# A change to a kernel

A Trainium2 kernel in raw Bass. Each change is traced through the code before it is run; then its result is given, and at the end why.

## The inputs

From the reference program:

~~~python
kernel_name = 'mk_flamingo_gated_d1_seqx_r2_fdb9d1'
~~~

The reference program's inputs, by name, type and shape:

~~~text
x: float32 [2, 1024, 2048]
ctx_4096: float32 [2, 2048, 2048]
g_xattn: float32 [1]
g_ffn: float32 [1]
L0_xattn_x1_scale: float32 [1]
L0_xattn_x1_zp: float32 [1]
L0_xattn_x2_scale: float32 [1]
L0_xattn_x2_zp: float32 [1]
L0_ffn_qweight: int32 [8, 2048, 64]
L0_ffn_lut4: float32 [2048, 16]
L0_ffn_lut8: float32 [2048, 256]
L0_ffn_bias: float32 [2048]
~~~

## The kernel

This version passes the check below. Parts that the changes do not touch are left out, as marked.

~~~python
import numpy as np
import concourse.bass as bass
from concourse import mybir
from contextlib import ExitStack, contextmanager
F32 = mybir.dt.float32
F16 = mybir.dt.float16
I32 = mybir.dt.int32
ALU = mybir.AluOpType
ACT = mybir.ActivationFunctionType
AX = mybir.AxisListType
P = 128
B, S, D = 2, 1024, 2048
KT = D // P
TB = S // P
NT = B * TB
NC = 256
CH = D // NC
PAIRS = TB // 2
KP = KT // 4
OT = D // P
WORDS = D // 32
LEVELS = 16
UI = D // 2
EPS = 1e-5
ROUND = float(2 ** 23)
MID = 128.0
NSCALE = 1024.0
def at(ap, i):
    v = ap[:, bass.ds(i, 1)]
    names = ["x", *(["a", "b", "c", "d", "e"][:len(ap.shape) - 2])]
    if len(names) == 1:
        return v
    return v.rearrange(f"p {' '.join(names)} -> p (x {names[1]}) {' '.join(names[2:])}")
class Steps:
    def __init__(self):
        self.n, self.lead = 0, 0
    def tick(self):
        self.n += 1
        return self.lead + self.n
    @contextmanager
    def loop(self, eng, trips, per):
        n, lead = self.n, self.lead
        with eng.Fori(0, trips) as i:
            self.lead = i * per + lead
            yield i
        assert self.n == n + per, (self.n - n, per)
        self.n, self.lead = n + trips * per, lead
def build(nc, x, ctx, g_xattn, g_ffn, x1_scale, x1_zp, x2_scale, x2_zp, qweight, lut4, lut8, bias, consts, out):
    es = ExitStack()
    with es:
        def sb(name, shape, dt):
            return es.enter_context(nc.sbuf_tensor(name, shape, dt))
        def pb(name, shape, dt):
            return es.enter_context(nc.psum_tensor(name, shape, dt))
        def sem(name):
            return es.enter_context(nc.semaphore(name))
# ... lines 57 to 59 left out
        x1_spill = nc.dram_tensor("x1_spill", [NT, P, D], F32, kind="Internal").ap()
        rows_spill = nc.dram_tensor("rows_spill", [2, D], F32, kind="Internal").ap()
        slots = sb("slots", [P, NT, D], F32)
# ... lines 63 to 65 left out
        def carve(at, kib, dt):
            return work[:, int(at * 256):int((at + kib) * 256)].bitcast(dt)
# ... lines 68 to 70 left out
        rowf = carve(64, 8, F32).rearrange("p (s n) -> p s n", s=2)
        q1b = carve(72, 4, F16).rearrange("p (s n) -> p s n", s=2)
        hl = carve(72, 4, F16).rearrange("p (s h n) -> p s h n", s=2, h=2)
# ... lines 74 to 80 left out
        ysc = carve(68, 4, F32).rearrange("p (s n) -> p s n", s=2)
        xo = carve(64, 4, F32).rearrange("p (s n) -> p s n", s=2)
        par = sb("par", [P, 6], F32)
        S1, Z1, S2, Z2 = range(4)
        der = sb("der", [P, 14], F32)
        RS1, RS2, TX, TF, ALPHA, C1, C2, AC1, AC2, KCC, SS, TFN, CC1, CC2 = range(14)
        flag = sb("flag", [P, 1], I32)
        ident = sb("ident", [P, P], F16)
        st1 = sb("st1", [P, 2, 4, 6], F32)
        st2 = sb("st2", [P, TB, 4, 6], F32)
        mark = sb("mark", [P, 6], F32)
        mv1 = sb("mv1", [P, 2, 2], F32)
        mv = sb("mv", [P, 2, TB, 2], F32)
        ln = sb("ln", [P, 4, TB], F32)
        lq = sb("lq", [P, 2, TB], F32)
        lnx = sb("lnx", [P, 2, TB], F32)
# ... lines 97 to 112 left out
        x_in = [sem(f"x_in{t}") for t in range(TB)]
        xb_in = sem("xb_in")
        ctx_in = [sem(f"ctx_in{j}") for j in range(4)]
        paced, dve_paced = sem("paced"), sem("dve_paced")
        dve_done = sem("dve_done")
# ... lines 118 to 122 left out
        var_ready, root_ready, ln_ready = sem("var_ready"), sem("root_ready"), sem("ln_ready")
        row_scaled = sem("row_scaled")
        q1b_ready = sem("q1b_ready")
        q1_full, n_full, w_full = sem("q1_full"), sem("n_full"), sem("w_full")
        tp_free = sem("tp_free")
        ctx_scaled, q2_ready = sem("ctx_scaled"), sem("q2_ready")
        a_done, x1_added = sem("a_done"), sem("x1_added")
        spilled = sem("spilled")
        n_scaled, hi_ready, hl_ready = sem("n_scaled"), sem("hi_ready"), sem("hl_ready")
        qw_in = sem("qw_in")
        masks_made, unit_ready = sem("masks_made"), sem("unit_ready")
        ro_ready, ro_out, rows_in = sem("ro_ready"), sem("ro_out"), sem("rows_in")
        xo_in = [sem(f"xo_in{s}") for s in range(2)]
        xo_biased = sem("xo_biased")
        f_done, f_free, y_ready = sem("f_done"), sem("f_free"), sem("y_ready")
        out_done = [sem(f"out_done{s}") for s in range(2)]
        PA = CH * PAIRS
        PF = NT // 2
        UC = 2 * NC // P
        Q1 = 2 * TB
        PN = 4 * TB
        block = es.enter_context(nc.Block())
        @block.sync
        def _(sp):
            for n, t in enumerate((x1_scale, x1_zp, x2_scale, x2_zp, g_xattn, g_ffn)):
                sp.dma_start(par[:, n:n + 1], t.partition_broadcast(P)).then_inc(par_in, 16)
            sp.dma_start(lut[:, :, :], lut4.rearrange("(t p) v -> p t v", p=P)).then_inc(lut_in, 16)
            sp.dma_start(bia[:, :], bias.rearrange("(t p) -> p t", p=P), allow_slow_non_contiguous=True).then_inc(lut_in, 16)
            def load_ctx(b, c, first=False):
                for j in range(4):
                    if not first:
                        sp.wait_ge(q2_ready, c * 4 + (4 * b * CH + j - 3))
                    sp.dma_start(ctx_st[:, j], ctx_v[b, :, j * KP:(j + 1) * KP, bass.ds(c * NC, NC)]).then_inc(ctx_in[j], 16)
            for t in range(2):
                sp.dma_start(slots[:, t], x_v[t]).then_inc(x_in[t], 16)
            load_ctx(0, 0, first=True)
            for t in range(2, TB):
                sp.dma_start(slots[:, t], x_v[t]).then_inc(x_in[t], 16)
            load_ctx(0, 1)
            sp.wait_ge(ro_ready, 2)
            for r in range(2):
                sp.dma_start(rows_spill[r].rearrange("(t p) -> p t", p=P), ro[:, r], allow_slow_non_contiguous=True).then_inc(ro_out, 16)
            for c in range(2, CH):
                load_ctx(0, c)
                if c < 2 + PAIRS:
                    k = c - 2
                    if k:
                        sp.wait_ge(xb_in, 16 * k)
                    T = TB + 2 * k
                    sp.dma_start(slots[:, T:T + 2], x_v[T:T + 2].rearrange("t p d -> p t d")).then_inc(xb_in, 16)
            load_ctx(1, 0)
            with sp.Fori(1, CH) as c:
                load_ctx(1, c)
            def load_qw(o, s, n, masks):
                if masks is not None:
                    sp.wait_ge(masks_made, masks)
                    sp.wait_ge(qw_in, n * 16)
                sp.dma_start(at(qw, s), qweight[0:4, bass.ds(o * P, P), :].rearrange("b p w -> p b w")).then_inc(qw_in, 16)
            def load_rows(c, s):
                sp.dma_start(at(rows, s), rows_spill[:, bass.ds(c * NC, NC)].partition_broadcast(P)).then_inc(rows_in, 16)
            def load_x1(c, t, pp):
                sp.dma_start(xo[:, pp].rearrange("p (t n) -> p t n", t=2),
                             x1_spill[bass.ds(t, 2), :, bass.ds(c * NC, NC)].rearrange("t p n -> p t n")).then_inc(xo_in[pp], 16)
            sp.wait_ge(a_done, 2 * PA)
            sp.wait_ge(q2_ready, 2 * 4 * CH)
            sp.dma_start(cst[:, :], consts.partition_broadcast(P)).then_inc(cst_in, 16)
            load_qw(0, 0, 0, None)
            sp.wait_ge(qw_in, 16)
            load_qw(1, 1, 1, None)
            sp.wait_ge(ro_out, 32)
            load_rows(0, 0)
            sp.wait_ge(spilled, 32)
            sp.wait_ge(hl_ready, 2 * PN)
            for pp in range(2):
                load_x1(0, 2 * pp, pp)
            for o in range(2):
                load_qw(2 + o, o, 2 + o, 2 + 2 * o)
            def ffn_chunk(c, s, rows_next=True, codes_next=True, last=False):
                if rows_next:
                    load_rows(c + 1, 1 - s)
                for o in range(2):
                    for h in range(2):
                        for pp in range(2):
                            n = c * PF + (o * 4 + h * 2 + pp)
                            t = o * 8 + h * 4 + pp * 2
                            sp.wait_ge(y_ready, n + 1)
                            sp.dma_start(out_v[bass.ds(t, 2), :, bass.ds(c * NC, NC)].rearrange("t p n -> p t n"),
                                         xo[:, pp].rearrange("p (t n) -> p t n", t=2)).then_inc(out_done[pp], 16)
                            sp.wait_ge(out_done[pp], c * 64 + (o * 32 + h * 16 + 16))
                            if h == 0:
                                load_x1(c, t + 4, pp)
                            elif not last:
                                load_x1(c + o, 8 + 2 * pp - o * 8, pp)
                    if codes_next:
                        load_qw(c * 2 + (o + 4), o, c * 2 + (o + 4), c * 4 + (o * 2 + 6))
# ... lines 218 to 232 left out
        def _(pool):
            pool.memset(ones[:, :], 1.0).then_inc(ones_ready, 1)
            pool.memset(ident[:, :], 0.0).then_inc(ident_zero, 1)
            pool.wait_ge(ident_zero, 1)
            pool.affine_select(out=ident[:, :], in_=ident[:, :], compare_op=ALU.not_equal, fill=1.0, base=0,
                               pattern=[[-1, P]], channel_multiplier=1).then_inc(ident_ready, 1)
            pool.memset(mark[:, 0:2], 0.0).then_inc(ident_ready, 1)
            pool.wait_ge(ident_ready, 2)
            def pace(i=0):
                nc.gpsimd.tensor_tensor(mark[:, i:i + 1], mark[:, 1:2], mark[:, 1:2], ALU.add).then_inc(paced, 1)
            def halves(T, first=False):
                for u in range(4):
                    n = T * 4 + u
                    f = rowf[:, u % 2, 0:512]
                    if first and u < 2:
                        pool.wait_ge(q1_full, 2 * Q1)
                    else:
                        pool.wait_ge(n_full, n - 1)
                    pool.wait_ge(n_scaled, n + 1)
                    pace()
                    nc.gpsimd.tensor_copy(hl[:, u % 2, 0], f).then_inc(hi_ready, 1)
                    pool.wait_ge(hi_ready, n + 1)
                    nc.gpsimd.tensor_tensor(hl[:, u % 2, 1], f, hl[:, u % 2, 0], ALU.subtract).then_inc(hl_ready, 1)
            halves(0, first=True)
            with pool.Fori(1, NT) as T:
                halves(T)
            def bias_chunk(c, s):
                with pool.Fori(0, 4) as q:
                    for pp in range(2):
                        pool.wait_ge(rows_in, c * 16 + 16)
                        pool.wait_ge(xo_in[pp], c * 64 + q * 16 + 16)
                        pace(4 + pp)
                        v = xo[:, pp].rearrange("p (t n) -> p t n", t=2)
                        b = rows[:, bass.ds(s, 1), 1].broadcast_to([P, 2, NC])
                        nc.gpsimd.tensor_tensor(v, v, b, ALU.add).then_inc(xo_biased, 1)
            with pool.Fori(0, 4) as cp:
                with pool.Fori(0, 2) as c2:
                    bias_chunk(cp * 2 + c2, c2)
        @block.scalar
        def _(act):
            act.wait_ge(par_in, 96)
            nc.scalar.activation(der[:, TX:TX + 2], par[:, 4:6], ACT.Tanh).then_inc(tanh_ready, 1)
            def root(n):
                act.wait_ge(var_ready, n)
                nc.scalar.activation(ln[:, 1, :], ln[:, 0, :], ACT.Sqrt).then_inc(root_ready, 1)
            def ctx_piece(j, n):
                act.wait_ge(ctx_in[j], n * 16 + 16)
                v = ctx_st[:, j].rearrange("p k n -> p (k n)")
                nc.scalar.activation(v, v, ACT.Relu, bias=par[:, Z2:Z2 + 1], scale=der[:, RS2:RS2 + 1]).then_inc(ctx_scaled, 1)
            def q1_rows(b):
                act.wait_ge(ln_ready, b + 1)
                def scale(t, h, free):
                    if free is not None:
                        act.wait_ge(q1b_ready, free)
                    nc.scalar.activation(rowf[:, h], at(slots[:, :, h * UI:(h + 1) * UI], t + b * TB), ACT.Relu,
                                         bias=lq[:, 1, bass.ds(t, 1)], scale=lq[:, 0, bass.ds(t, 1)]).then_inc(row_scaled, 1)
                def copy_out(t, h):
                    act.wait_ge(q1_full, t * 2 + (b * Q1 + h + 1))
                    nc.scalar.activation(at(q1T[:, :, h * 8:(h + 1) * 8, :].rearrange("p t k m -> p t (k m)"), t),
                                         tph[:, h], ACT.Copy).then_inc(tp_free, 1)
                for h in range(2):
                    scale(0, h, b * Q1 + h - 1 if b else None)
                if b:
                    act.wait_ge(a_done, PA)
                with act.Fori(1, TB) as t:
                    for h in range(2):
                        scale(t, h, t * 2 + (b * Q1 + h - 1))
                        copy_out(t - 1, h)
                for h in range(2):
                    copy_out(TB - 1, h)
            def n_scale(T, t, u, first=False):
                if first and u < 2:
                    act.wait_ge(q1b_ready, 2 * Q1)
                else:
                    act.wait_ge(hl_ready, T * 4 + (u - 1))
                nc.scalar.activation(rowf[:, u % 2, 0:512], at(slots[:, :, u * 512:(u + 1) * 512], T), ACT.Identity,
                                     bias=lnx[:, 1, bass.ds(t, 1)], scale=lnx[:, 0, bass.ds(t, 1)]).then_inc(n_scaled, 1)
            def n_out(T, u):
                act.wait_ge(n_full, T * 4 + (u + 1))
                nc.scalar.activation(at(nT[:, :, u * 4:(u + 1) * 4].rearrange("p t k h m -> p t (k h m)"), T),
                                     tph[:, u % 2], ACT.Copy).then_inc(tp_free, 1)
            def n_tile(T, t, pieces=None, first=False):
                for u in range(4):
                    if pieces is not None:
                        ctx_piece(u, pieces)
                    n_scale(T, t, u, first)
                    if u:
                        n_out(T, u - 1)
                n_out(T, 3)
            act.wait_ge(der_ready, 1)
            for j in range(4):
                ctx_piece(j, 0)
            root(1)
            q1_rows(0)
            with act.Fori(1, CH + 1) as c:
                for j in range(4):
                    ctx_piece(j, c)
            root(2)
            act.wait_ge(x1_added, PA)
            act.dma_start(x1_spill[0:TB].rearrange("t p d -> p t d"), slots[:, 0:TB]).then_inc(spilled, 16)
            q1_rows(1)
            root(3)
            act.wait_ge(ln_ready, 3)
            act.wait_ge(spilled, 16)
            n_tile(0, 0, pieces=CH + 1, first=True)
            with act.Fori(1, TB - 1) as t:
                n_tile(t, t, pieces=t + (CH + 1))
            n_tile(TB - 1, TB - 1)
            act.wait_ge(x1_added, 2 * PA)
            act.dma_start(x1_spill[TB:NT].rearrange("t p d -> p t d"), slots[:, TB:NT]).then_inc(spilled, 16)
            root(4)
            act.wait_ge(ln_ready, 4)
            act.wait_ge(spilled, 32)
            def w_out(s, o, h, n):
                for v in range(2):
                    act.wait_ge(w_full, n * 2 + (v + 1))
                    k = h * 8 + v * 4
                    dst = wT[:, bass.ds(s, 1), k:k + 4, :, bass.ds(o * P, P)].rearrange("p a k h m -> p (a k) h m")
                    nc.scalar.activation(dst, tph[:, v].rearrange("p (k h m) -> p k h m", k=4, h=2), ACT.Copy).then_inc(tp_free, 1)
            with act.Fori(0, 2) as o:
                for h in range(2):
# ... lines 354 to 357 left out
            def w_chunk(c, s, free):
                if free is not None:
                    act.wait_ge(f_done, free)
                with act.Fori(0, 2) as o:
                    for h in range(2):
                        w_out(s, o, h, c * UC + o * 2 + h)
# ... lines 364 to 368 left out
        def _(dve):
            V = nc.vector
            own = Steps()
            def after(v):
                dve.wait_ge(dve_done, v)
            V.memset(mark[:, 3:4], 0.0).then_inc(dve_done, 1)
            own.tick()
            def pace():
                V.tensor_copy(mark[:, 2:3], mark[:, 3:4]).then_inc(dve_paced, 1)
            def col(i):
                return der[:, i:i + 1]
            dve.wait_ge(par_in, 96)
            V.reciprocal(col(RS1), par[:, S1:S1 + 1]).then_inc(dve_done, 1)
            own.tick()
            V.reciprocal(col(RS2), par[:, S2:S2 + 1]).then_inc(der_ready, 1)
            V.tensor_scalar(col(C1), par[:, Z1:Z1 + 1], -1.0, MID, ALU.mult, ALU.add).then_inc(dve_done, 1)
            own.tick()
            V.tensor_scalar(col(C2), par[:, Z2:Z2 + 1], -1.0, MID, ALU.mult, ALU.add).then_inc(dve_done, 1)
            own.tick()
            V.tensor_tensor(col(SS), par[:, S1:S1 + 1], par[:, S2:S2 + 1], ALU.mult).then_inc(dve_done, 1)
            after(own.tick())
            dve.wait_ge(tanh_ready, 1)
# ... lines 391 to 434 left out
            dve.wait_ge(ro_ready, 2)
            def x_stats(t, T, k):
                for j in range(4):
                    V.bn_stats(st1[:, k, j], at(slots[:, :, j * 512:(j + 1) * 512], T)).then_inc(dve_done, 1)
                    a = own.tick()
                after(a)
                pace()
                V.bn_aggr(mv1[:, k], st1[:, k].rearrange("p a n -> p (a n)")).then_inc(dve_done, 1)
                after(own.tick())
                V.tensor_copy(at(mv[:, 0], t), mv1[:, k]).then_inc(dve_done, 1)
                own.tick()
            def normal(w, n):
                after(own.n)
                V.tensor_scalar(ln[:, 0], mv[:, w, :, 1], EPS, None, ALU.add).then_inc(var_ready, 1)
                dve.wait_ge(root_ready, n)
                V.reciprocal(ln[:, 2], ln[:, 1]).then_inc(dve_done, 1)
                after(own.tick())
                V.tensor_tensor(ln[:, 3], ln[:, 2], ln[:, 2], ALU.mult).then_inc(dve_done, 1)
                after(own.tick())
                V.tensor_tensor(ln[:, 3], ln[:, 3], ln[:, 0], ALU.mult).then_inc(dve_done, 1)
                after(own.tick())
                V.tensor_scalar(ln[:, 3], ln[:, 3], -0.5, 1.5, ALU.mult, ALU.add).then_inc(dve_done, 1)
                after(own.tick())
                V.tensor_tensor(ln[:, 3], ln[:, 3], ln[:, 2], ALU.mult).then_inc(dve_done, 1)
                after(own.tick())
            def normal_q1(n):
                normal(0, n)
                V.tensor_scalar(lq[:, 0], ln[:, 3], col(RS1), None, ALU.mult).then_inc(dve_done, 1)
                after(own.tick())
                V.tensor_tensor(ln[:, 2], mv[:, 0, :, 0], lq[:, 0], ALU.mult).then_inc(dve_done, 1)
                after(own.tick())
                V.tensor_scalar(lq[:, 1], ln[:, 2], -1.0, par[:, Z1:Z1 + 1], ALU.mult, ALU.add).then_inc(ln_ready, 1)
            def normal_n(n):
                after(own.n)
                for t in range(TB):
                    V.bn_aggr(mv[:, 1, t], st2[:, t].rearrange("p a n -> p (a n)")).then_inc(dve_done, 1)
                    own.tick()
                normal(1, n)
                V.tensor_scalar(lnx[:, 0], ln[:, 3], NSCALE, None, ALU.mult).then_inc(dve_done, 1)
                after(own.tick())
                V.tensor_tensor(ln[:, 2], mv[:, 1, :, 0], lnx[:, 0], ALU.mult).then_inc(dve_done, 1)
                after(own.tick())
                V.tensor_scalar(lnx[:, 1], ln[:, 2], -1.0, None, ALU.mult).then_inc(ln_ready, 1)
            def to_integer(dst, v, ready):
                V.tensor_scalar(v, v, 255.0, ROUND, ALU.min, ALU.add).then_inc(dve_done, 1)
                after(own.tick())
                V.tensor_scalar(dst, v, -(ROUND + MID), None, ALU.add).then_inc(ready, 1)
            def q2_piece(j, n, s):
                dve.wait_ge(ctx_scaled, n * 4 + (j + 1))
                to_integer(q2[:, s, j * KP:(j + 1) * KP].rearrange("p k n -> p (k n)"),
                           ctx_st[:, j].rearrange("p k n -> p (k n)"), q2_ready)
            def q1_rows(b):
                def half(t, h, read):
                    n = t * 2 + (b * Q1 + h)
                    dve.wait_ge(row_scaled, n + 1)
                    if read:
                        dve.wait_ge(q1_full, n - 1)
                    to_integer(q1b[:, h], rowf[:, h], q1b_ready)
                    with dve.If(off_mid > 0):
                        dve.wait_ge(q1b_ready, n + 1)
                        V.tensor_reduce(rsum[:, h, bass.ds(t, 1)], q1b[:, h], AX.X, ALU.add).then_inc(row_summed, 1)
                        dve.wait_ge(row_summed, n + 1)
                        pace()
                    dve.end_ifs()
                for h in range(2):
                    half(0, h, read=b > 0)
                with own.loop(dve, TB - 1, 2) as t:
                    for h in range(2):
                        half(t + 1, h, read=True)
                with dve.If(off_mid > 0):
                    V.tensor_tensor(rterm[:, :], rsum[:, 0], rsum[:, 1], ALU.add).then_inc(row_termed, 1)
                    dve.wait_ge(row_termed, 2 * b + 1)
                    V.tensor_scalar(rterm[:, :], rterm[:, :], col(AC2), col(KCC), ALU.mult, ALU.add).then_inc(row_termed, 1)
                    dve.wait_ge(row_termed, 2 * b + 2)
                dve.end_ifs()
            def chunk(b, c, s, pieces, both=None):
                n = c + b * CH
                with dve.If(off_mid > 0):
                    dve.wait_ge(csum_ready, n + 1)
                    for t in range(TB):
                        v = slots[:, b * TB + t, bass.ds(c * NC, NC)]
                        V.scalar_tensor_tensor(v, csum, col(AC1), v, ALU.mult, ALU.add).then_inc(shifted, 1)
                        dve.wait_ge(shifted, n * 16 + (2 * t + 1))
                        V.tensor_scalar(v, v, rterm[:, t:t + 1], None, ALU.add).then_inc(shifted, 1)
                    dve.wait_ge(shifted, n * 16 + 16)
                    pace()
                dve.end_ifs()
                for p in range(PAIRS):
                    if pieces:
                        if p == 0 and not (isinstance(n, int) and n == 0):
                            dve.wait_ge(a_done, n * 4)
                        q2_piece(p, n + 1, 1 - s)
                    dve.wait_ge(a_done, n * 4 + (p + 1))
                    T = b * TB + 2 * p
                    v = slots[:, T:T + 2, bass.ds(c * NC, NC)]
                    V.scalar_tensor_tensor(v, acc[:, p % 2].rearrange("p (t n) -> p t n", t=2), col(ALPHA), v,
                                           ALU.mult, ALU.add).then_inc(x1_added, 1)
                    if both is not None:
                        dve.wait_ge(x1_added, n * 4 + (p + 1))
                        for t in (2 * p, 2 * p + 1):
                            V.bn_stats(at(st2[:, t], both), slots[:, b * TB + t, bass.ds(both * 2 * NC, 2 * NC)]).then_inc(dve_done, 1)
                            own.tick()
            TWO = 2 * PAIRS + 2 * PAIRS
            for t in range(TB):
                dve.wait_ge(x_in[t], 16)
                x_stats(t, t, t % 2)
                if t == 1:
                    for j in range(4):
                        q2_piece(j, 0, 0)
            normal_q1(1)
            q1_rows(0)
            chunk(0, 0, 0, True)
            with own.loop(dve, 3, TWO + 12) as i:
# ... lines 548 to 552 left out
            dve.wait_ge(xb_in, 64)
            for t in (6, 7):
                x_stats(t, TB + t, t % 2)
            chunk(0, CH - 1, 1, True, 3)
            dve.wait_ge(row_scaled, Q1)
            normal_q1(2)
            q1_rows(1)
            normal_n(3)
            chunk(1, 0, 0, True)
            with own.loop(dve, 3, TWO) as i:
                for k in range(2):
                    chunk(1, i * 2 + (k + 1), 1 - k, True, i if k == 0 else None)
            chunk(1, CH - 1, 1, False, 3)
            dve.wait_ge(n_scaled, PN)
            normal_n(4)
            def unit(o, s, h, n, free):
                def codes(b):
                    w = at(qw[:, :, b, h * 32:(h + 1) * 32], s)
                    return w.rearrange("p (w j) -> p w j", j=1).broadcast_to([P, 32, 32])
                def table(v):
                    return cst[:, v * 32:(v + 1) * 32].rearrange("p (a j) -> p a j", a=1).broadcast_to([P, 32, 32])
                def cells(t):
                    return t.rearrange("p (w j) -> p w j", j=32)
                made = {}
                def leaf(i, dst, name):
                    V.tensor_scalar(dst, m0[:, :], at(lutd[:, :, i:i + 1], o), at(lutp[:, :, 2 * i:2 * i + 1], o),
                                    ALU.bitwise_and, ALU.bitwise_xor).then_inc(dve_done, 1)
                    made[name] = own.tick()
                def choose(dst, mask, src, name):
                    V.copy_predicated(dst, mask, src).then_inc(dve_done, 1)
                    made[name] = own.tick()
# ... lines 584 to 601 left out
                leaf(2, t2, "l2")
                choose(r, m13[:, :], t1, "g0")
                leaf(3, t3, "l3")
                yield
                after(made["l3"])
                leaf(4, t1, "l4")
                choose(t2, m13[:, :], t3, "g1")
                after(made["g1"])
                leaf(5, t3, "l5")
                choose(r, m2[:, :], t2, "h0")
# ... lines 612 to 627 left out
            UNIT = 4 + 8 + 6
            def finish(c, m, s, pp):
                dve.wait_ge(rows_in, c * 16 + 16)
                dve.wait_ge(f_done, m + 1)
                V.tensor_tensor(ysc[:, pp].rearrange("p (t n) -> p t n", t=2), acc[:, pp].rearrange("p (t n) -> p t n", t=2),
                                rows[:, bass.ds(s, 1), 0].broadcast_to([P, 2, NC]), ALU.mult).then_inc(f_free, 1)
                dve.wait_ge(xo_biased, m + 1)
                dve.wait_ge(f_free, m + 1)
                V.tensor_tensor(xo[:, pp], xo[:, pp], ysc[:, pp], ALU.add).then_inc(y_ready, 1)
            dve.wait_ge(cst_in, 16)
            for o in range(2):
                dve.wait_ge(qw_in, 16 * (o + 1))
                for h in range(2):
                    n = 2 * o + h
                    for _ in unit(o, o, h, n, 2 * n - 2 if n > 1 else None):
                        pass
            def ffn_chunk(c, s, produce):
                with own.loop(dve, 2, 2 * UNIT if produce else 0) as o:
                    if produce:
                        dve.wait_ge(qw_in, c * 32 + o * 16 + 48)
                    for h in range(2):
                        n = c * UC + o * 2 + (h + UC)
                        m = c * PF + o * 4 + 2 * h
                        if produce:
                            made = unit(c * 2 + o + 2, o, h, n, n * 2 - 2)
                            next(made)
                        finish(c, m, s, 0)
                        if produce:
                            next(made)
                        finish(c, m + 1, s, 1)
            with own.loop(dve, 3, 2 * UC * UNIT) as cp:
                with own.loop(dve, 2, UC * UNIT) as c2:
                    ffn_chunk(cp * 2 + c2, c2, True)
            ffn_chunk(6, 0, True)
            ffn_chunk(7, 1, False)
        @block.tensor
        def _(pe):
            fills = Steps()
            def bank_free(first=False):
                v = fills.tick()
                if not first:
                    pe.wait_ge(tp_free, v - 2)
            def q1_fill(b, t, h, first=False):
                pe.wait_ge(q1b_ready, t * 2 + (b * Q1 + h + 1))
                bank_free(first)
                for k in range(8):
# ... lines 674 to 683 left out
            def w_fill(h, n):
                pe.wait_ge(unit_ready, n + 1)
                words = res[:, h].bitcast(F16).rearrange("p (k m e) -> p e k m", m=P, e=2)
                for v in range(2):
                    bank_free()
                    for k in range(4):
                        for e in range(2):
                            j = 2 * k + e
                            last = nc.tensor.transpose(tph[:, v, j * P:(j + 1) * P], words[:, e, 4 * v + k], ident[:, :])
                    last.then_inc(w_full, 1)
# ... lines 694 to 701 left out
            def chunk(b, c, s, first=False, tile=None):
                n = c + b * CH
                pe.wait_ge(q2_ready, n * 4 + 4)
                with pe.If(off_mid > 0):
                    if not first:
                        pe.wait_ge(shifted, n * 16)
                    for k in range(KT):
                        last = nc.tensor.matmul(csum, ones[:, :], q2[:, s, k], start=k == 0, stop=k == KT - 1)
                    last.then_inc(csum_ready, 1)
                pe.end_ifs()
                for p in range(PAIRS):
                    product(b, n, p, s, None if first and p < 2 else n * 4 + (p - 1))
                    if tile is not None:
                        n_fill(tile, p)
# ... lines 716 to 743 left out
            def ffn_tile(t, s, pp, i):
                dst = acc[:, pp, i * NC:(i + 1) * NC]
                for k in range(KT):
                    hi, lo = at(nT[:, :, k, 0], t), at(nT[:, :, k, 1], t)
                    w_hi, w_lo = at(wT[:, :, k, 0], s), at(wT[:, :, k, 1], s)
                    nc.tensor.matmul(dst, hi, w_hi, start=k == 0, stop=False)
                    nc.tensor.matmul(dst, hi, w_lo, start=False, stop=False)
                    last = nc.tensor.matmul(dst, lo, w_hi, start=False, stop=k == KT - 1)
                return last
            W_OUT = 2 * Q1 + 2 * PN
            def ffn_chunk(c, s, produce, first=False):
                def quarter(o, h):
                    for pp in range(2):
                        m = c * PF + o * 4 + (2 * h + pp)
                        if first and o == 0 and h == 0:
                            pe.wait_ge(x1_added, 2 * PA)
                        else:
                            pe.wait_ge(f_free, m - 1)
                        pe.wait_ge(tp_free, c * 8 + (W_OUT + 8))
                        for i in range(2):
                            last = ffn_tile(o * 8 + (4 * h + 2 * pp + i), s, pp, i)
                        last.then_inc(f_done, 1)
                    if produce:
                        w_fill(h, c * UC + o * 2 + (UC + h))
                if first:
                    for o in range(2):
                        for h in range(2):
                            quarter(o, h)
                else:
                    with fills.loop(pe, 2, 4 if produce else 0) as o:
                        for h in range(2):
                            quarter(o, h)
# ... lines 776 to 780 left out
_INS = ["x", "ctx_4096", "g_xattn", "g_ffn", "L0_xattn_x1_scale", "L0_xattn_x1_zp", "L0_xattn_x2_scale",
        "L0_xattn_x2_zp", "L0_ffn_qweight", "L0_ffn_lut4", "L0_ffn_lut8", "L0_ffn_bias"]
def kernel(**inputs):
# ... lines 784 to 791 left out
    for name in [*_INS, "bit_tables"]:
        a = arrays[name]
        args.append(nc.dram_tensor(name, a.shape, mybir.dt.from_np(a.dtype), kind="ExternalInput").ap())
    args.append(nc.dram_tensor("out", (B, S, D), F32, kind="ExternalOutput").ap())
# ... lines 796 to 799 left out
~~~

## The check

Each version is built for the chip and then run in the instruction-level simulator with its race detector on. The run must end, and the outputs must be finite and agree with the reference within bounds. A version can fail by a data race, a semaphore race, a deadlock, NaN or inf, wrong values, a read of memory that it has not written, or a refusal by the build. The simulator fills memory that was never written with NaN and refuses most reads of bytes that still belong to an earlier tile.

## Change 1, to the kernel above

~~~diff
--- before.py
+++ after.py
@@ -88,7 +88,7 @@
         ident = sb("ident", [P, P], F16)
         st1 = sb("st1", [P, 2, 4, 6], F32)
         st2 = sb("st2", [P, TB, 4, 6], F32)
-        mark = sb("mark", [P, 6], F32)
+        mark = sb("mark", [P, 8], F32)
         mv1 = sb("mv1", [P, 2, 2], F32)
         mv = sb("mv", [P, 2, TB, 2], F32)
         ln = sb("ln", [P, 4, TB], F32)
@@ -140,6 +140,7 @@
         PF = NT // 2
         UC = 2 * NC // P
         Q1 = 2 * TB
+        XG = TB // 2
         PN = 4 * TB
         block = es.enter_context(nc.Block())
         @block.sync
@@ -162,8 +163,15 @@
             sp.wait_ge(ro_ready, 2)
             for r in range(2):
                 sp.dma_start(rows_spill[r].rearrange("(t p) -> p t", p=P), ro[:, r], allow_slow_non_contiguous=True).then_inc(ro_out, 16)
+            def spill(b, i):
+                sp.wait_ge(x1_added, i * (2 * PAIRS) + (b * PA + 2 * PAIRS))
+                t = slice(b * TB, b * TB + TB)
+                sp.dma_start(x1_spill[t, :, bass.ds(i * 2 * NC, 2 * NC)].rearrange("t p n -> p t n"),
+                             slots[:, t, bass.ds(i * 2 * NC, 2 * NC)]).then_inc(spilled, 16)
             for c in range(2, CH):
                 load_ctx(0, c)
+                if c in (4, 6):
+                    spill(0, c // 2 - 2)
                 if c < 2 + PAIRS:
                     k = c - 2
                     if k:
@@ -171,8 +179,17 @@
                     T = TB + 2 * k
                     sp.dma_start(slots[:, T:T + 2], x_v[T:T + 2].rearrange("t p d -> p t d")).then_inc(xb_in, 16)
             load_ctx(1, 0)
-            with sp.Fori(1, CH) as c:
-                load_ctx(1, c)
+            spill(0, 2)
+            load_ctx(1, 1)
+            spill(0, 3)
+            load_ctx(1, 2)
+            load_ctx(1, 3)
+            with sp.Fori(2, CH // 2) as i:
+                load_ctx(1, i * 2)
+                spill(1, i - 2)
+                load_ctx(1, i * 2 + 1)
+            for i in (2, 3):
+                spill(1, i)
             def load_qw(o, s, n, masks):
                 if masks is not None:
                     sp.wait_ge(masks_made, masks)
@@ -191,12 +208,12 @@
             load_qw(1, 1, 1, None)
             sp.wait_ge(ro_out, 32)
             load_rows(0, 0)
-            sp.wait_ge(spilled, 32)
+            for o in range(2):
+                load_qw(2 + o, o, 2 + o, 2 + 2 * o)
+            sp.wait_ge(spilled, 128)
             sp.wait_ge(hl_ready, 2 * PN)
             for pp in range(2):
                 load_x1(0, 2 * pp, pp)
-            for o in range(2):
-                load_qw(2 + o, o, 2 + o, 2 + 2 * o)
             def ffn_chunk(c, s, rows_next=True, codes_next=True, last=False):
                 if rows_next:
                     load_rows(c + 1, 1 - s)
@@ -238,49 +255,40 @@
                                pattern=[[-1, P]], channel_multiplier=1).then_inc(ident_ready, 1)
             pool.memset(mark[:, 0:2], 0.0).then_inc(ident_ready, 1)
             pool.wait_ge(ident_ready, 2)
-            def pace(i=0):
+            def pace(i):
                 nc.gpsimd.tensor_tensor(mark[:, i:i + 1], mark[:, 1:2], mark[:, 1:2], ALU.add).then_inc(paced, 1)
-            def halves(T, first=False):
-                for u in range(4):
-                    n = T * 4 + u
-                    f = rowf[:, u % 2, 0:512]
-                    if first and u < 2:
-                        pool.wait_ge(q1_full, 2 * Q1)
-                    else:
-                        pool.wait_ge(n_full, n - 1)
-                    pool.wait_ge(n_scaled, n + 1)
-                    pace()
-                    nc.gpsimd.tensor_copy(hl[:, u % 2, 0], f).then_inc(hi_ready, 1)
-                    pool.wait_ge(hi_ready, n + 1)
-                    nc.gpsimd.tensor_tensor(hl[:, u % 2, 1], f, hl[:, u % 2, 0], ALU.subtract).then_inc(hl_ready, 1)
-            halves(0, first=True)
-            with pool.Fori(1, NT) as T:
-                halves(T)
-            def bias_chunk(c, s):
+            with pool.Fori(0, NT * 2) as i:
+                for u in range(2):
+                    pool.wait_ge(n_scaled, i * 4 + (2 * u + 2))
+                    nc.gpsimd.tensor_tensor(hl[:, u, 1], rowf[:, u, 0:512], hl[:, u, 0], ALU.subtract).then_inc(hl_ready, 1)
+            def last_sums(c, s):
                 with pool.Fori(0, 4) as q:
                     for pp in range(2):
+                        n = c * PF + q * 2 + (pp + 1)
                         pool.wait_ge(rows_in, c * 16 + 16)
                         pool.wait_ge(xo_in[pp], c * 64 + q * 16 + 16)
                         pace(4 + pp)
                         v = xo[:, pp].rearrange("p (t n) -> p t n", t=2)
                         b = rows[:, bass.ds(s, 1), 1].broadcast_to([P, 2, NC])
                         nc.gpsimd.tensor_tensor(v, v, b, ALU.add).then_inc(xo_biased, 1)
+                        pool.wait_ge(xo_biased, n)
+                        pool.wait_ge(f_free, n)
+                        nc.gpsimd.tensor_tensor(xo[:, pp], xo[:, pp], ysc[:, pp], ALU.add).then_inc(y_ready, 1)
             with pool.Fori(0, 4) as cp:
                 with pool.Fori(0, 2) as c2:
-                    bias_chunk(cp * 2 + c2, c2)
+                    last_sums(cp * 2 + c2, c2)
         @block.scalar
         def _(act):
             act.wait_ge(par_in, 96)
             nc.scalar.activation(der[:, TX:TX + 2], par[:, 4:6], ACT.Tanh).then_inc(tanh_ready, 1)
-            def root(n):
+            def root(n, t=slice(0, TB)):
                 act.wait_ge(var_ready, n)
-                nc.scalar.activation(ln[:, 1, :], ln[:, 0, :], ACT.Sqrt).then_inc(root_ready, 1)
+                nc.scalar.activation(ln[:, 1, t], ln[:, 0, t], ACT.Sqrt).then_inc(root_ready, 1)
             def ctx_piece(j, n):
                 act.wait_ge(ctx_in[j], n * 16 + 16)
                 v = ctx_st[:, j].rearrange("p k n -> p (k n)")
                 nc.scalar.activation(v, v, ACT.Relu, bias=par[:, Z2:Z2 + 1], scale=der[:, RS2:RS2 + 1]).then_inc(ctx_scaled, 1)
             def q1_rows(b):
-                act.wait_ge(ln_ready, b + 1)
                 def scale(t, h, free):
                     if free is not None:
                         act.wait_ge(q1b_ready, free)
@@ -290,23 +298,42 @@
                     act.wait_ge(q1_full, t * 2 + (b * Q1 + h + 1))
                     nc.scalar.activation(at(q1T[:, :, h * 8:(h + 1) * 8, :].rearrange("p t k m -> p t (k m)"), t),
                                          tph[:, h], ACT.Copy).then_inc(tp_free, 1)
-                for h in range(2):
-                    scale(0, h, b * Q1 + h - 1 if b else None)
-                if b:
+                if b == 0:
+                    for t in range(TB):
+                        if t % 2 == 0:
+                            act.wait_ge(ln_ready, t // 2 + 1)
+                        for h in range(2):
+                            scale(t, h, t * 2 + h - 1 if t else None)
+                            if t:
+                                copy_out(t - 1, h)
+                            if h == 0 and t % 2 and t < TB - 1:
+                                root(t // 2 + 2, slice(t + 1, t + 3))
+                        if t == 0:
+                            for j in range(4):
+                                ctx_piece(j, 0)
+                else:
+                    act.wait_ge(ln_ready, XG + 1)
+                    for h in range(2):
+                        scale(0, h, Q1 + h - 1)
                     act.wait_ge(a_done, PA)
-                with act.Fori(1, TB) as t:
-                    for h in range(2):
-                        scale(t, h, t * 2 + (b * Q1 + h - 1))
-                        copy_out(t - 1, h)
+                    with act.Fori(1, TB) as t:
+                        for h in range(2):
+                            scale(t, h, t * 2 + (Q1 + h - 1))
+                            copy_out(t - 1, h)
                 for h in range(2):
                     copy_out(TB - 1, h)
             def n_scale(T, t, u, first=False):
+                def scaled(dst):
+                    nc.scalar.activation(dst, at(slots[:, :, u * 512:(u + 1) * 512], T), ACT.Identity,
+                                         bias=lnx[:, 1, bass.ds(t, 1)], scale=lnx[:, 0, bass.ds(t, 1)]).then_inc(n_scaled, 1)
                 if first and u < 2:
                     act.wait_ge(q1b_ready, 2 * Q1)
+                    act.wait_ge(q1_full, 2 * Q1)
                 else:
                     act.wait_ge(hl_ready, T * 4 + (u - 1))
-                nc.scalar.activation(rowf[:, u % 2, 0:512], at(slots[:, :, u * 512:(u + 1) * 512], T), ACT.Identity,
-                                     bias=lnx[:, 1, bass.ds(t, 1)], scale=lnx[:, 0, bass.ds(t, 1)]).then_inc(n_scaled, 1)
+                    act.wait_ge(n_full, T * 4 + (u - 1))
+                scaled(rowf[:, u % 2, 0:512])
+                scaled(hl[:, u % 2, 0])
             def n_out(T, u):
                 act.wait_ge(n_full, T * 4 + (u + 1))
                 nc.scalar.activation(at(nT[:, :, u * 4:(u + 1) * 4].rearrange("p t k h m -> p t (k h m)"), T),
@@ -320,29 +347,25 @@
                         n_out(T, u - 1)
                 n_out(T, 3)
             act.wait_ge(der_ready, 1)
-            for j in range(4):
-                ctx_piece(j, 0)
-            root(1)
+            root(1, slice(0, 2))
             q1_rows(0)
-            with act.Fori(1, CH + 1) as c:
+            with act.Fori(1, CH) as c:
                 for j in range(4):
                     ctx_piece(j, c)
-            root(2)
-            act.wait_ge(x1_added, PA)
-            act.dma_start(x1_spill[0:TB].rearrange("t p d -> p t d"), slots[:, 0:TB]).then_inc(spilled, 16)
+            root(XG + 1)
+            for j in range(4):
+                ctx_piece(j, CH)
             q1_rows(1)
-            root(3)
-            act.wait_ge(ln_ready, 3)
-            act.wait_ge(spilled, 16)
+            root(XG + 2)
+            act.wait_ge(ln_ready, XG + 2)
+            act.wait_ge(spilled, 64)
             n_tile(0, 0, pieces=CH + 1, first=True)
             with act.Fori(1, TB - 1) as t:
                 n_tile(t, t, pieces=t + (CH + 1))
             n_tile(TB - 1, TB - 1)
-            act.wait_ge(x1_added, 2 * PA)
-            act.dma_start(x1_spill[TB:NT].rearrange("t p d -> p t d"), slots[:, TB:NT]).then_inc(spilled, 16)
-            root(4)
-            act.wait_ge(ln_ready, 4)
-            act.wait_ge(spilled, 32)
+            root(XG + 3)
+            act.wait_ge(ln_ready, XG + 3)
+            act.wait_ge(spilled, 128)
             def w_out(s, o, h, n):
                 for v in range(2):
                     act.wait_ge(w_full, n * 2 + (v + 1))
@@ -373,8 +396,8 @@
                 dve.wait_ge(dve_done, v)
             V.memset(mark[:, 3:4], 0.0).then_inc(dve_done, 1)
             own.tick()
-            def pace():
-                V.tensor_copy(mark[:, 2:3], mark[:, 3:4]).then_inc(dve_paced, 1)
+            def pace(i=2):
+                V.tensor_copy(mark[:, i:i + 1], mark[:, 3:4]).then_inc(dve_paced, 1)
             def col(i):
                 return der[:, i:i + 1]
             dve.wait_ge(par_in, 96)
@@ -443,27 +466,27 @@
                 after(own.tick())
                 V.tensor_copy(at(mv[:, 0], t), mv1[:, k]).then_inc(dve_done, 1)
                 own.tick()
-            def normal(w, n):
+            def normal(w, n, t=slice(0, TB)):
                 after(own.n)
-                V.tensor_scalar(ln[:, 0], mv[:, w, :, 1], EPS, None, ALU.add).then_inc(var_ready, 1)
+                V.tensor_scalar(ln[:, 0, t], mv[:, w, t, 1], EPS, None, ALU.add).then_inc(var_ready, 1)
                 dve.wait_ge(root_ready, n)
-                V.reciprocal(ln[:, 2], ln[:, 1]).then_inc(dve_done, 1)
-                after(own.tick())
-                V.tensor_tensor(ln[:, 3], ln[:, 2], ln[:, 2], ALU.mult).then_inc(dve_done, 1)
-                after(own.tick())
-                V.tensor_tensor(ln[:, 3], ln[:, 3], ln[:, 0], ALU.mult).then_inc(dve_done, 1)
-                after(own.tick())
-                V.tensor_scalar(ln[:, 3], ln[:, 3], -0.5, 1.5, ALU.mult, ALU.add).then_inc(dve_done, 1)
-                after(own.tick())
-                V.tensor_tensor(ln[:, 3], ln[:, 3], ln[:, 2], ALU.mult).then_inc(dve_done, 1)
-                after(own.tick())
-            def normal_q1(n):
-                normal(0, n)
-                V.tensor_scalar(lq[:, 0], ln[:, 3], col(RS1), None, ALU.mult).then_inc(dve_done, 1)
-                after(own.tick())
-                V.tensor_tensor(ln[:, 2], mv[:, 0, :, 0], lq[:, 0], ALU.mult).then_inc(dve_done, 1)
-                after(own.tick())
-                V.tensor_scalar(lq[:, 1], ln[:, 2], -1.0, par[:, Z1:Z1 + 1], ALU.mult, ALU.add).then_inc(ln_ready, 1)
+                V.reciprocal(ln[:, 2, t], ln[:, 1, t]).then_inc(dve_done, 1)
+                after(own.tick())
+                V.tensor_tensor(ln[:, 3, t], ln[:, 2, t], ln[:, 2, t], ALU.mult).then_inc(dve_done, 1)
+                after(own.tick())
+                V.tensor_tensor(ln[:, 3, t], ln[:, 3, t], ln[:, 0, t], ALU.mult).then_inc(dve_done, 1)
+                after(own.tick())
+                V.tensor_scalar(ln[:, 3, t], ln[:, 3, t], -0.5, 1.5, ALU.mult, ALU.add).then_inc(dve_done, 1)
+                after(own.tick())
+                V.tensor_tensor(ln[:, 3, t], ln[:, 3, t], ln[:, 2, t], ALU.mult).then_inc(dve_done, 1)
+                after(own.tick())
+            def normal_q1(n, t=slice(0, TB)):
+                normal(0, n, t)
+                V.tensor_scalar(lq[:, 0, t], ln[:, 3, t], col(RS1), None, ALU.mult).then_inc(dve_done, 1)
+                after(own.tick())
+                V.tensor_tensor(ln[:, 2, t], mv[:, 0, t, 0], lq[:, 0, t], ALU.mult).then_inc(dve_done, 1)
+                after(own.tick())
+                V.tensor_scalar(lq[:, 1, t], ln[:, 2, t], -1.0, par[:, Z1:Z1 + 1], ALU.mult, ALU.add).then_inc(ln_ready, 1)
             def normal_n(n):
                 after(own.n)
                 for t in range(TB):
@@ -496,11 +519,23 @@
                         dve.wait_ge(row_summed, n + 1)
                         pace()
                     dve.end_ifs()
-                for h in range(2):
-                    half(0, h, read=b > 0)
-                with own.loop(dve, TB - 1, 2) as t:
-                    for h in range(2):
-                        half(t + 1, h, read=True)
+                if b == 0:
+                    for t in range(TB):
+                        for h in range(2):
+                            half(t, h, read=t > 0)
+                        for T in (2, 3) if t == 0 else (t + 3,):
+                            if T < TB:
+                                dve.wait_ge(x_in[T], 16)
+                                x_stats(T, T, T % 2)
+                        if t % 2 == 0 and t < TB - 2:
+                            normal_q1(t // 2 + 2, slice(t + 2, t + 4))
+                        if t == 1:
+                            for j in range(4):
+                                q2_piece(j, 0, 0)
+                else:
+                    with own.loop(dve, TB, 2) as t:
+                        for h in range(2):
+                            half(t, h, read=True)
                 with dve.If(off_mid > 0):
                     V.tensor_tensor(rterm[:, :], rsum[:, 0], rsum[:, 1], ALU.add).then_inc(row_termed, 1)
                     dve.wait_ge(row_termed, 2 * b + 1)
@@ -535,13 +570,10 @@
                             V.bn_stats(at(st2[:, t], both), slots[:, b * TB + t, bass.ds(both * 2 * NC, 2 * NC)]).then_inc(dve_done, 1)
                             own.tick()
             TWO = 2 * PAIRS + 2 * PAIRS
-            for t in range(TB):
+            for t in range(2):
                 dve.wait_ge(x_in[t], 16)
                 x_stats(t, t, t % 2)
-                if t == 1:
-                    for j in range(4):
-                        q2_piece(j, 0, 0)
-            normal_q1(1)
+            normal_q1(1, slice(0, 2))
             q1_rows(0)
             chunk(0, 0, 0, True)
             with own.loop(dve, 3, TWO + 12) as i:
@@ -553,18 +585,18 @@
             dve.wait_ge(xb_in, 64)
             for t in (6, 7):
                 x_stats(t, TB + t, t % 2)
+            dve.wait_ge(row_scaled, Q1)
+            normal_q1(XG + 1)
             chunk(0, CH - 1, 1, True, 3)
-            dve.wait_ge(row_scaled, Q1)
-            normal_q1(2)
             q1_rows(1)
-            normal_n(3)
+            normal_n(XG + 2)
             chunk(1, 0, 0, True)
             with own.loop(dve, 3, TWO) as i:
                 for k in range(2):
                     chunk(1, i * 2 + (k + 1), 1 - k, True, i if k == 0 else None)
             chunk(1, CH - 1, 1, False, 3)
-            dve.wait_ge(n_scaled, PN)
-            normal_n(4)
+            dve.wait_ge(n_scaled, 2 * PN)
+            normal_n(XG + 3)
             def unit(o, s, h, n, free):
                 def codes(b):
                     w = at(qw[:, :, b, h * 32:(h + 1) * 32], s)
@@ -602,9 +634,9 @@
                 leaf(2, t2, "l2")
                 choose(r, m13[:, :], t1, "g0")
                 leaf(3, t3, "l3")
-                yield
                 after(made["l3"])
                 leaf(4, t1, "l4")
+                yield
                 choose(t2, m13[:, :], t3, "g1")
                 after(made["g1"])
                 leaf(5, t3, "l5")
@@ -629,37 +661,42 @@
             def finish(c, m, s, pp):
                 dve.wait_ge(rows_in, c * 16 + 16)
                 dve.wait_ge(f_done, m + 1)
+                if not (isinstance(m, int) and m < 2):
+                    dve.wait_ge(y_ready, m - 1)
                 V.tensor_tensor(ysc[:, pp].rearrange("p (t n) -> p t n", t=2), acc[:, pp].rearrange("p (t n) -> p t n", t=2),
                                 rows[:, bass.ds(s, 1), 0].broadcast_to([P, 2, NC]), ALU.mult).then_inc(f_free, 1)
-                dve.wait_ge(xo_biased, m + 1)
-                dve.wait_ge(f_free, m + 1)
-                V.tensor_tensor(xo[:, pp], xo[:, pp], ysc[:, pp], ALU.add).then_inc(y_ready, 1)
             dve.wait_ge(cst_in, 16)
-            for o in range(2):
+            for n in range(UC + 1):
+                o, h = n // 2, n % 2
                 dve.wait_ge(qw_in, 16 * (o + 1))
-                for h in range(2):
-                    n = 2 * o + h
-                    for _ in unit(o, o, h, n, 2 * n - 2 if n > 1 else None):
-                        pass
-            def ffn_chunk(c, s, produce):
+                for _ in unit(o, o % 2, h, n, 2 * n - 2 if n > 1 else None):
+                    pass
+            def quarter(c, o, h, s, produce):
+                n = c * UC + o * 2 + (h + UC + 1)
+                m = c * PF + o * 4 + 2 * h
+                if produce:
+                    dve.wait_ge(qw_in, c * 32 + o * 16 + (48 + 16 * h))
+                    pace(6)
+                    made = unit(c * 2 + o + (2 + h), 1 - o if h else o, 1 - h, n, n * 2 - 2)
+                    next(made)
+                finish(c, m, s, 0)
+                if produce:
+                    next(made)
+                finish(c, m + 1, s, 1)
+            def straight_chunk(c, s, units):
+                for q in range(UC):
+                    quarter(c, q // 2, q % 2, s, q < units)
+            def looped_chunk(c, s, produce):
                 with own.loop(dve, 2, 2 * UNIT if produce else 0) as o:
-                    if produce:
-                        dve.wait_ge(qw_in, c * 32 + o * 16 + 48)
                     for h in range(2):
-                        n = c * UC + o * 2 + (h + UC)
-                        m = c * PF + o * 4 + 2 * h
-                        if produce:
-                            made = unit(c * 2 + o + 2, o, h, n, n * 2 - 2)
-                            next(made)
-                        finish(c, m, s, 0)
-                        if produce:
-                            next(made)
-                        finish(c, m + 1, s, 1)
-            with own.loop(dve, 3, 2 * UC * UNIT) as cp:
-                with own.loop(dve, 2, UC * UNIT) as c2:
-                    ffn_chunk(cp * 2 + c2, c2, True)
-            ffn_chunk(6, 0, True)
-            ffn_chunk(7, 1, False)
+                        quarter(c, o, h, s, produce)
+            straight_chunk(0, 0, UC)
+            with own.loop(dve, 2, 2 * UC * UNIT) as cp:
+                for k in range(2):
+                    looped_chunk(cp * 2 + (k + 1), 1 - k, True)
+            looped_chunk(5, 1, True)
+            straight_chunk(6, 0, UC - 1)
+            looped_chunk(7, 1, False)
         @block.tensor
         def _(pe):
             fills = Steps()
@@ -763,8 +800,8 @@
                         for i in range(2):
                             last = ffn_tile(o * 8 + (4 * h + 2 * pp + i), s, pp, i)
                         last.then_inc(f_done, 1)
-                    if produce:
-                        w_fill(h, c * UC + o * 2 + (UC + h))
+                        if produce and pp == 0:
+                            w_fill(h, c * UC + o * 2 + (UC + h))
                 if first:
                     for o in range(2):
                         for h in range(2):
~~~

### Trace

1. Hunks in order.
- `mark` 6→8 columns; `XG = 4`.
- SP: `spill(b, i)` DMAs 512-column groups of `slots` to `x1_spill` (8 × `spilled` += 16); `load_qw(2)`, `load_qw(3)` move ahead of the `spilled`/`hl_ready` waits.
- Pool: `halves` becomes one subtract; `last_sums` takes over the final add and `y_ready`.
- ACT: sliced `root`, unrolled `q1_rows(0)`, `n_scale` writes `rowf` and `hl[:, ., 0]`, spill DMAs removed.
- DVE: sliced `normal`, stats interleaved into `q1_rows(0)`, `normal_q1(XG + 1)` before the last chunk of batch 0, `yield` one leaf later, five units up front, units one ahead.
- PE: `w_fill` after `pp == 0`.

2. Does SP deadlock on the spills? PA = 32, PAIRS = 4. `spill(0, 0)` waits `x1_added` 8; the preceding `load_ctx(0, 4)` waits `q2_ready` 13..16, pieces made in chunk 2, after chunk 1 finished its adds. `spill(0, 1)` needs 16, behind pieces of chunk 4. `spill(0, 2)` needs 24, behind `load_ctx(1, 0)`, whose pieces come in chunk 6. `load_ctx(1, 1)` needs `q2_ready` 33..36, made in chunk 7; `spill(0, 3)` needs 32, the end of chunk 7. `load_ctx(1, 2)` needs chunk 8's pieces. In the loop, i=2: `load_ctx(1, 4)` then `spill(1, 0)` at 40 (chunk 1 of batch 1 done, while pieces at 48 come in its chunk 2). The last two need 56 and 64. No wait depends on something SP issues later.

3. Can `spilled` >= 64 be met by the wrong DMAs? `spill(1, 0)` needs `x1_added` 40. DVE's `chunk(1, 0)` first needs `ctx_scaled` 37, which ACT raises only inside `n_tile(0, 0, pieces=CH + 1)`, after its wait for 64. So 64 means the first four, all complete; 128 is the full total. DMA completion needs the full count, as the Trainium skill's DMA page says, and these waits ask for it.

4. Removed ACT waits `x1_added`: is x1 finished when ACT reads or overwrites slots? `spilled` 64 contains SP's wait for 32 and `spilled` 128 contains 64. Each column group is also complete, shifts included, because chunks 2i and 2i+1 precede count 8i+8.

5. Grouped normalisation. DVE: x 0, 1, then `normal_q1(1, 0:2)`; ACT `root(1)` on the same slice. t=0: halves 0, stats 2 and 3, `normal_q1(2, 2:4)` awaiting `root_ready` 2. ACT meanwhile scales 0, runs ctx pieces, does `scale(1, 0, 1)`, `copy_out(0, 0)` and `root(2)`; these need `q1b_ready` 1 and `q1_full` 1, both from half(0, 0). No cycle. t=1: stats 4 and `q2_piece`. t=2: stats 5, `normal_q1(3, 4:6)`; ACT's `root(3)` at t=3 needs `q1b_ready` 5, already there. t=4: stats 7, `normal_q1(4, 6:8)`; stats 6 came at t=3. ACT at t=6 awaits `ln_ready` 4. The slices of `ln` and `lq` are disjoint while earlier groups are read, so overwriting is excluded.

6. `normal_q1(5)` rewrites all of `lq`; `row_scaled` 16 precedes it. ACT runs pieces 1..7, then `root(5)`, then piece 8. DVE's chunk 6 needs piece 7 and chunk 7 needs piece 8: matching order. `root(6)` and `root(7)` match `normal_n(6)` and `normal_n(7)`. The loop over TB trips has two ticks per trip.

7. `hl` handover. Piece n=4T+u. ACT awaits `hl_ready` n-1 and `n_full` n-1, so Pool and PE have finished n-2 in that slot. Pool awaits 2n+2: `i*4 + 2u + 2` with n=2i+u, so both ACT writes landed; 32×2 = 64 subtracts = 2*PN. Pool's dropped `n_full` wait is inherited from ACT, and PE's read of hi follows `hl_ready`. For the first two pieces ACT awaits `q1b_ready` 32 and `q1_full` 32. Does the `tensor_reduce` on `q1b` in the `off_mid` branch escape those? ACT's `ln_ready` XG+2 follows `row_summed` and `row_termed` on DVE. `n_scaled` 64 = 2*PN is exactly batch 0's increments. `n_fill` is left out; no printed line outside the removed Pool code uses `hi_ready`.
ACT writing f16 SBUF from fp32 is an ordinary activation; the rounding target equals the old copy's.

8. Aliasing: `xo` and `ysc` lie over `rowf`. `load_x1` still awaits `hl_ready` 64. The first `ysc` write awaits `f_done`, behind PE's `tp_free` 104, behind every `n_out`. Ordered. The early `load_qw` writes only slots already loaded once, gated by `masks_made` 2 and 4.

9. Final sums. For m, DVE awaits `f_done` m+1 and `y_ready` m-1, so Pool has consumed `ysc` of m-2. Pool: bias, `xo_biased` n, `f_free` n, add. Its reuse of `xo` goes through SP's store and `xo_in`. `rows` is reloaded after all eight `y_ready` of the chunk before, which imply both DVE's and Pool's reads. All operands are SBUF on Pool; the PSUM read stays on DVE.

10. Units one ahead. Prefix n=0..4; n=4 uses slot 0, `qw_in` 48, from `load_qw(2)` gated by masks 2. Quarter: n = 4c+2o+h+5. h=0: word group 2c+o+2, slot o, half 1. h=1: group 2c+o+3, slot 1-o, half 0. Waits 48 and 64 plus 32c+16o equal 16·(group+1). First: n=5, group 2, 48. Quarter (0,1,1): n=8, wait 80, load 4, issued after `y_ready` 4 and masks 6 (unit 5, made in the first quarter). Middle: chunk 3, o=0, h=1: n=18, group 9, wait 160. Last: chunk 6, q=2: n=31, wait 256 = load 15. Total 32 units.

11. PE/DVE cycle? In quarter q PE runs tile pp=0, then fill n-1, whose unit was made one quarter earlier, then pp=1. DVE unit n needs `w_full` 2n-2, i.e. fill n-2 from the previous quarter. `finish(m)` needs only the first tile. Bank releases by ACT need `f_done` of earlier chunks; the exact `free` arguments are not printed. Four fills per trip still match `fills.loop`. No circle appears.

12. Ticks: the moved `yield` changes no count; `2 * UC * UNIT` covers two looped chunks, and s alternates 1,0 for chunks 1..4, then 1, 0, 1. `pace(6)` has its own column, inside the eight; `pace(4 + pp)` keeps columns 4 and 5. Successive `pace(6)` writes are separated by waits on later DVE work. `mark` grows by 8 bytes.

13. Weighing: no fault was found. The riskiest new access is ACT's write of `hl[:, u % 2, 0]`, closed by `act.wait_ge(n_full, T * 4 + (u - 1))` with the `hl_ready` wait, and by `q1_full` 32 for the first two pieces. Residual risk lies in left-out lines (`n_fill`, parts of `unit`, ACT's chunk calls). The forecast is a pass.

Verdict before the run: it passes the check (chance of passing: 80 in 100).

### Result

The version passed the check.

## Why change 1 passed

A near version failed with a data race:

~~~text
RaceCondition: Single-core race (core 0)
WRITE(mark) without proper synchronization with prior op WRITE(mark) which is DVE instruction #646, but this WRITE is only synchronized with DVE instructions through #645.
Prior Instruction I-3641 : DVE TensorCopy wait:S[masks_made]>=5 out=[dt.float32@mark_set+2:[[6, 128], [1, 1]]] in=[dt.float32@mark_set+3:[[6, 128], [1, 1]]]  update:S[dve_paced]++1
Current Instruction I-3644 : DVE TensorCopy wait:S[qw_in]>=48 out=[dt.float32@mark_set+2:[[6, 128], [1, 1]]] in=[dt.float32@mark_set+3:[[6, 128], [1, 1]]]  update:S[dve_paced]++1
~~~

From that version to this one:

~~~diff
--- before.py
+++ after.py
@@ -89,5 +89,5 @@
         st1 = sb("st1", [P, 2, 4, 6], F32)
         st2 = sb("st2", [P, TB, 4, 6], F32)
-        mark = sb("mark", [P, 6], F32)
+        mark = sb("mark", [P, 8], F32)
         mv1 = sb("mv1", [P, 2, 2], F32)
         mv = sb("mv", [P, 2, TB, 2], F32)
@@ -397,6 +397,6 @@
             V.memset(mark[:, 3:4], 0.0).then_inc(dve_done, 1)
             own.tick()
-            def pace():
-                V.tensor_copy(mark[:, 2:3], mark[:, 3:4]).then_inc(dve_paced, 1)
+            def pace(i=2):
+                V.tensor_copy(mark[:, i:i + 1], mark[:, 3:4]).then_inc(dve_paced, 1)
             def col(i):
                 return der[:, i:i + 1]
@@ -677,5 +677,5 @@
                 if produce:
                     dve.wait_ge(qw_in, c * 32 + o * 16 + (48 + 16 * h))
-                    pace()
+                    pace(6)
                     made = unit(c * 2 + o + (2 + h), 1 - o if h else o, 1 - h, n, n * 2 - 2)
                     next(made)
~~~

The change adds another DVE marker write: each producing quarter now runs `pace(6)` straight after its `qw_in` wait. The break was possible there, because a marker write is an ordinary write and must be ordered after the previous write of the same column.

In the near version the quarter called `pace()`, so it wrote `mark_set+2`. The message pairs it (wait `qw_in` >= 48: c=0, o=0, h=0) with an earlier write of `mark_set+2` after `masks_made` >= 5. That earlier line is not printed; it is likely the marker inside `unit` for n=4, the last unit made up front. DVE was synchronized through #645 and the earlier write was #646, so no wait covered it.

In the passing version `pace(6)` writes column 6, which no other printed line writes, and `mark` has eight columns. One `pace(6)` is ordered before the next because `next(made)` runs the unit through `after(made["l3"])`, a wait on `dve_done` increments issued after that `pace(6)`. In the kernel before the change the printed quarter code held no marker of its own.

The deciding rule comes from the message: on DVE, a same-engine write of the same bytes needs a wait or an explicit drain that covers the earlier one. The Trainium skill likewise denies that DVE queue order makes a same-engine read-after-write safe.

On a chip. No chip run of this version is shown, and a pass in the simulator leaves that open.

The trace in hindsight. The forecast was right. 

Step 12 decided it: `pace(6)` "has its own column, inside the eight", and successive writes are "separated by waits on later DVE work". It named no line for the second claim; `after(made["l3"])` is one. It also did not name the pair that the near version hit, a quarter's marker against the one that likely stands inside `unit`, and step 13 ranked ACT's `hl` write as the riskiest access.

The counts recompute: 32 units, `qw_in` 256 = 16 × 16 for n=31, `n_scaled` 64, `tp_free` 104.

Steps 7 and 11 rested partly on left-out lines (`n_fill`, the `free` arguments). The pass settles those doubts for the simulator.

To carry over. When a change adds another write to a shared scratch column on DVE, look for the last write of that same column, also inside called helpers, and for a wait that covers it; a separate column removes the pair, but repeats of the new write still need a wait between them.
